# A change to a kernel

A Trainium2 kernel in raw Bass. Each change is traced through the code before it is run; then its result is given, and at the end why.

## The inputs

The reference program's inputs, by name, type and shape:

~~~text
L0_attn_x: float32 [8, 512, 128]
L0_attn_Wq: float32 [128, 1024]
L0_attn_Wk: float32 [128, 1024]
L0_attn_Wv: float32 [128, 1024]
L0_attn_pre_proj: float32 [16, 16]
L0_attn_post_proj: float32 [16, 16]
L0_attn_mem_k: float32 [16, 16, 64]
L0_attn_mem_v: float32 [16, 16, 64]
L0_attn_Wo: float32 [1024, 128]
L0_attn_bo: float32 [128]
L0_ffn_W1: float32 [8, 128, 256]
L0_ffn_b1: float32 [8, 256]
L0_ffn_W3: float32 [8, 128, 256]
L0_ffn_b3: float32 [8, 256]
L0_ffn_W2: float32 [8, 256, 128]
L0_ffn_b2: float32 [8, 128]
L0_ffn_Wg: float32 [128, 8]
L0_ffn_bg: float32 [8]
L0_ffn_Wf: float32 [128, 128]
L0_ffn_bf: float32 [128]
L1_attn_norm_w: float32 [128]
L1_attn_norm_b: float32 [128]
L1_attn_qkv_w: float32 [384, 128]
L1_attn_qkv_b: float32 [384]
L1_attn_proj_w: float32 [128, 128]
L1_attn_proj_b: float32 [128]
L1_ffn_Wr: float32 [128, 8]
L1_ffn_W1: float32 [8, 128, 512]
L1_ffn_b1: float32 [8, 512]
L1_ffn_W2: float32 [8, 512, 128]
L1_ffn_b2: float32 [8, 128]
~~~

## The kernel

This version passes the check below. Parts that the changes do not touch are left out, as marked.

~~~python
from contextlib import ExitStack
import numpy as np
import concourse.bass as bass
from concourse import mybir
F32 = mybir.dt.float32
F32R = mybir.dt.float32r
BF16 = mybir.dt.bfloat16
ALU = mybir.AluOpType
ACT = mybir.ActivationFunctionType
AX = mybir.AxisListType
P = 128
B, T, C = 8, 512, 128
NT = T // P
H, DH, NM = 16, 64, 16
HC = H * DH // P
NIT = H // 2
E0, HID0 = 8, 256
# ... lines 18 to 22 left out
KEYS = NM + T
UNITS = 2 * NT
MISCS = ("keys1", "values0", "h1_0", "h3_0", "values1", "h1_1", "h3_1", "keys0", "out0", "out1")
MISC = len(MISCS)
# ... lines 27 to 30 left out
class Signal:
    def __init__(self, sem, per_row, preset=0):
        self.sem, self.per_row, self.preset = sem, per_row, preset
    def at(self, b, n):
        return b * self.per_row + (n + self.preset)
def build(nc, x, Wq, Wk, Wv, pre, post, mem_k, mem_v, Wo, bo, W1, b1, W3, b3, W2, b2, Wg, bg, Wf, bf,
          norm_w, norm_b, qkv_w, qkv_b, proj_w, proj_b, Wr, V1, c1, V2, c2, out):
    with ExitStack() as ctx:
# ... lines 39 to 42 left out
        def sem(name):
            return ctx.enter_context(nc.semaphore(name))
        sc = ps("sc", [P, 4, 512])
        tr = ps("tr", [P, 512])
        sa = ps("sa", [P, 512])
        mb = ps("mb", [P, 2, 512])
        x_next = sb("x_next", [P, NT, C])
        mt_all = sb("mt_all", [P, NIT + 1, 2, C])
        n_all = sb("n_all", [P, NIT, 2, C])
        g_all = sb("g_all", [P, NIT + 1, 2, NM])
        r_all = sb("r_all", [P, 2, C])
        w13_all = sb("w13_all", [P, E0 + 1, 2, HID0])
        w2f = sb("w2f", [P, E0, 2, C])
        b1c = sb("b1c", [P, E0, 2])
        b3c = sb("b3c", [P, E0, 2])
        b2f = sb("b2f", [E0 + 1, C])
        wg = sb("wg", [P, E0])
        bg_b = sb("bg_b", [P, E0])
        bo_row = sb("bo_row", [1, 1, C])
        ones_row = sb("ones_row", [1, P])
        v1_all = sb("v1_all", [P, E1, HID1])
        v2_all = sb("v2_all", [P, E1, HM1, C])
        c1c = sb("c1c", [P, E1, HM1])
        c2_b = sb("c2_b", [CAP, E1, C])
        qkvT = sb("qkvT", [P, 3, C])
        qk_bias = sb("qk_bias", [P, 2, C])
        v_bias = sb("v_bias", [P, 1])
        projT = sb("projT", [P, C])
        pb_b = sb("pb_b", [P, C])
        wr = sb("wr", [P, E1])
        ident = sb("ident", [P, P])
        ident_h = sb("ident_h", [P, P], BF16)
        causal = sb("causal", [P, P], BF16)
        before = sb("before", [P, P], BF16)
        ones_h = sb("ones_h", [P, P], BF16)
        slot_no = sb("slot_no", [P, CAP])
        ties0 = sb("ties0", [P, E0, E0])
# ... lines 80 to 86 stand in the diff
        wvT = arena[:, 3072:4096].rearrange("p (c n) -> p c n", c=HC)
        scaled = arena[:, 4096:8192].rearrange("p (c k n) -> p c k n", c=HC, k=4)
        one_hot = arena[:, 0:2560].rearrange("p (t e s) -> p t e s", t=NT, e=E1)
# ... lines 90 to 97 left out
        xnT = sb("xnT", [P, T])
# ... lines 99 to 111 left out
        wv = sb("wv", [P, NT, 2, C])
        top8 = sb("top8", [P, 2, 8])
        nmax = sb("nmax", [P, 2])
        den = sb("den", [P, 2])
        rden = sb("rden", [P, 2])
        ex = sb("ex", [P, 2, KEYS])
        kept = sb("kept", [P, 2, KEYS])
        attn = sb("attn", [P, 2, T])
        attnT = sb("attnT", [P, 2, T])
        attn_mem = sb("attn_mem", [P, NT, H, NM])
        memT = sb("memT", [P, 2, T])
        h1 = sb("h1", [P, 2, T])
        hu = sb("hu", [P, 2, T])
        ht = sb("ht", [P, 2, T])
        hh = sb("hh", [P, 2, T])
        x1 = sb("x1", [P, NT, C])
        sg = hh[:, 0, :].rearrange("p (t c) -> p t c", t=NT)
        hn = xb
        hT = attnT[:, 0, :]
        qk = attn[:, :, :].rearrange("p a (t k c) -> p (a t) k c", t=2, k=2)
# ... lines 132 to 135 left out
        cmax = sb("cmax", [P, 1])
        csum = sb("csum", [P, 1])
        aT = attnT[:, 1, :]
        s1 = sb("s1", [P, NT, C])
        chosen = sb("chosen", [P, NT, E1], BF16)
        pos = sb("pos", [P, NT, E1])
# ... lines 142 to 153 stand in the diff
            return Signal(sem(name), per_row, preset)
        mt_ready = [sig("mt0_ready", NIT, 1), sig("mt1_ready", NIT, 1)]
        w13_ready = sig("w13_ready", NIT * 4, 4)
        g_ready = [sig("g0_ready", NIT, 1), sig("g1_ready", NIT)]
# ... lines 158 to 163 left out
        misc_free = [sig(f"misc_free{i}", NIT * MISC // 2, 1) for i in range(2)]
# ... lines 165 to 168 left out
        kept_ready = sig("kept_ready", NIT * UNITS, 2)
        rden_ready = sig("rden_ready", NIT * UNITS)
        attn_ready = sig("attn_ready", NIT * UNITS, 2)
        tr_ready = sig("tr_ready", NIT * UNITS, 2)
        attnT_ready = sig("attnT_ready", NIT * UNITS, 1)
        av_done = sig("av_done", NIT * UNITS, 2)
        th_ready = sig("th_ready", NIT * 2)
        hh_ready = sig("hh_ready", NIT * 2)
        mem_kept = sig("mem_kept", NIT * UNITS, 2)
# ... lines 178 to 222 left out
        out_ready = sig("out_ready", 1, 1)
        stored = Signal(sem("stored"), 16, 16)
        block = ctx.enter_context(nc.Block())
        def score_slot(u, t):
            n = NM + P * (t + 1)
            at = 0 if n <= 512 else 512 - NM - 256
            flat = sc[:, 2 * (u % 2):2 * (u % 2) + 2, :].rearrange("p a n -> p (a n)")
            return flat[:, at:at + n], n
        def bank(i):
            return sc[:, i, :]
        def misc_done(b, it, name):
            return misc_ready.sem, misc_ready.at(b, it * MISC + MISCS.index(name) + 1)
# ... lines 235 to 293 stand in the diff
            with sp.Fori(0, B - 1) as b:
                sp.wait_ge(x_taken.sem, x_taken.at(b, 1))
                sp.dma_start(x_next[:, :, :], x[bass.ds(b + 1, 1)].rearrange("o (t p) c -> p (o t) c", p=P)
                             ).then_inc(x_loaded.sem, 16)
                store(b, out[bass.ds(b, 1)].rearrange("o t c -> (o t) c"))
            sp.wait_ge(x_taken.sem, x_taken.at(B - 1, 1))
# ... lines 300 to 306 stand in the diff
            pool.memset(ident_h[:, :], 0.0)
            pool.memset(causal[:, :], 0.0)
            pool.memset(before[:, :], 1.0)
            pool.memset(ones_h[:, :], 1.0)
            pool.memset(ties0[:, :, :], 1.0)
            pool.memset(ties1[:, :, :], 1.0)
# ... lines 313 to 320 stand in the diff
            for m in (ident, ident_h):
                pool.affine_select(out=m[:, :], in_=m[:, :], compare_op=ALU.not_equal, fill=1.0,
                                   base=0, pattern=[[-1, P]], channel_multiplier=1)
            pool.affine_select(out=causal[:, :], in_=causal[:, :], compare_op=ALU.is_ge, fill=MASKED,
                               base=0, pattern=[[-1, P]], channel_multiplier=1)
            pool.affine_select(out=before[:, :], in_=before[:, :], compare_op=ALU.is_gt, fill=0.0,
                               base=0, pattern=[[1, P]], channel_multiplier=-1)
            pool.affine_select(out=ties0[:, :, :], in_=ties0[:, :, :], compare_op=ALU.is_gt, fill=0.0,
# ... lines 329 to 355 stand in the diff
                    pool.wait_ge(rden_ready.sem, rden_ready.at(b, n))
                    pool.wait_ge(tr_ready.sem, tr_ready.at(b, n - 2))
                    pool.nop(nofuse=True)
                    pool.tensor_scalar(attn[:, u % 2, 0:P * (t + 1)], kept[:, u % 2, NM:NM + P * (t + 1)],
                                       rden[:, u % 2:u % 2 + 1], 1.0, ALU.mult, ALU.mult
                                       ).then_inc(attn_ready.sem, 1)
# ... lines 362 to 365 left out
                def next_w13(it, side, m):
                    pool.wait_ge(*misc_done(b, it, ("h1_", "h3_")[side] + str(m)))
                    pool.nop(nofuse=True)
                    split([w_hl[:, i, side:side + 1, m * P:(m + 1) * P] for i in range(2)],
                          w13_all[:, bass.ds(it + 1, 1), side, m * P:(m + 1) * P]).then_inc(w13_ready.sem, 1)
                def step(it, first=False):
# ... lines 372 to 402 left out
                for t in range(NT):
                    pool.wait_ge(one_hot_ready.sem, one_hot_ready.at(b, t + 1))
                    ins = pool.tensor_tensor(weighted[:, t, :, :], one_hot[:, t, :, :],
                                             pr[:, t, :].unsqueeze(2).to_broadcast([P, E1, CAP]), ALU.mult)
                ins.then_inc(weighted_ready.sem, 1)
# ... lines 408 to 444 stand in the diff
                if bias is None:
                    ins = act.activation(dst, mb[:, n, :], ACT.Copy)
                else:
                    ins = act.activation(dst, mb[:, n, :], ACT.Identity, bias=bias)
                return ins
            def row_start(b):
                act.wait_ge(xnT_ps.sem, xnT_ps.at(b, 1))
                act.activation(xnT[:, :], tr[:, :], ACT.Copy).then_inc(xnT_ready.sem, 1)
                yield
                act.wait_ge(key0_ps.sem, key0_ps.at(b, 1))
                act.activation(k_hl[:, 0, 0, NM:KEYS], sa[:, :], ACT.Copy).then_inc(key0_high.sem, 1)
# ... lines 456 to 460 left out
                act.activation(gatesT[:, :], tr[0:E0 + 1, :], ACT.Copy).then_inc(gatesT_ready.sem, 1)
# ... lines 462 to 468 left out
            with act.Fori(0, B) as b:
# ... lines 470 to 485 left out
                def turned(it, u):
                    t, n = u % NT, it * UNITS + u + 1
                    act.wait_ge(rden_ready.sem, rden_ready.at(b, n))
                    act.activation(attn_mem[:, t, bass.ds(2 * it + u // NT, 1), :],
                                   kept[:, u % 2:u % 2 + 1, 0:NM], ACT.Copy, scale=rden[:, u % 2:u % 2 + 1]
                                   ).then_inc(mem_kept.sem, 1)
                    act.wait_ge(tr_ready.sem, tr_ready.at(b, n))
                    act.wait_ge(av_done.sem, av_done.at(b, n - 2))
                    act.activation(attnT[:, u % 2, 0:P * (t + 1)], tr[:, 0:P * (t + 1)], ACT.Copy
                                   ).then_inc(attnT_ready.sem, 1)
# ... lines 496 to 547 left out
                act.activation(cwT[:, :], tr[:, 0:C], ACT.Copy).then_inc(cwT_ready.sem, 1)
                act.wait_ge(aT_ps.sem, aT_ps.at(b, 1))
                act.activation(aT, bank(2), ACT.Copy).then_inc(aT_ready.sem, 1)
                for half in range(2):
                    act.wait_ge(buf_ps.sem, buf_ps.at(b, half + 1))
                    act.activation(bufT[:, 4 * half:4 * half + 4, :].rearrange("p e s -> p (e s)"),
                                   bank(half)[:, 0:4 * CAP], ACT.Copy).then_inc(buf_ready.sem, 1)
                start = row_start(b + 1)
                for e in range(E1):
# ... lines 557 to 562 left out
                    act.activation(backT[e], bank(2 + e % 2)[0:CAP, :], ACT.Copy).then_inc(back_ready.sem, 1)
                    if e in START_AT:
                        next(start)
                for half, z in enumerate((sa[:, 0:2 * C], bank(0)[:, 0:2 * C])):
                    act.wait_ge(comb_ps.sem, comb_ps.at(b, half + 1))
                    act.activation(sg[:, 2 * half:2 * half + 2, :].rearrange("p t c -> p (t c)"), z, ACT.Tanh, scale=0.5
# ... lines 569 to 617 stand in the diff
                dve.drain()
                for t in range(NT):
                    dve.bn_aggr(mv[:, t, :], stats[:, t, :])
                dve.drain()
                dve.tensor_scalar(veps[:, :], mv[:, :, 1], EPS, None, ALU.add).then_inc(var_ready.sem, 1)
            def normed(b, n, src, dst):
# ... lines 624 to 628 left out
            def softmax_top2(b, n, logits, bias, ties):
# ... lines 630 to 634 left out
                dve.drain()
                dve.tensor_reduce(red[:, :], lg[:, :, :], AX.X, ALU.max)
                dve.drain()
# ... lines 638 to 660 left out
            def gate(g, z):
                dve.scalar_tensor_tensor(out=g, in0=g, scalar=1.0, in1=z, op0=ALU.add, op1=ALU.mult)
                dve.drain()
            def gated(g, s, base, dst):
                dve.scalar_tensor_tensor(out=g, in0=g, scalar=0.5, in1=s, op0=ALU.mult, op1=ALU.mult)
                dve.drain()
                return dve.tensor_tensor(dst, g, base, ALU.add)
            def row_variance(b):
                dve.wait_ge(x_loaded.sem, x_loaded.at(b, 16))
                dve.tensor_copy(xb[:, :, :], x_next[:, :, :]).then_inc(x_taken.sem, 1)
                dve.drain()
                variance(xb)
            def row_gates(b):
                dve.wait_ge(xnT_ready.sem, xnT_ready.at(b, 1))
                dve.tensor_copy(x_hl[:, 0, :], xnT[:, :])
                dve.drain()
                dve.tensor_tensor(x_hl[:, 1, :], xnT[:, :], x_hl[:, 0, :], ALU.subtract).then_inc(xhl_ready.sem, 1)
                softmax_top2(b, 1, tr[:, 0:NT * E0].rearrange("p (t e) -> p t e", t=NT), bg_b, ties0)
                dve.tensor_tensor(gates[:, :, 0:E0], pr[:, :, :], rank[:, :, :], ALU.mult).then_inc(gates_ready.sem, 1)
                dve.wait_ge(key0_high.sem, key0_high.at(b, 1))
                dve.tensor_tensor(k_hl[:, 1, 0, NM:KEYS], sa[:, :], k_hl[:, 0, 0, NM:KEYS], ALU.subtract
# ... lines 682 to 687 stand in the diff
                dve.nop(nofuse=True)
                def top(it, u):
                    t, n = u % NT, it * UNITS + u + 1
                    src, w = score_slot(u, t)
                    dve.wait_ge(sc_ready.sem, sc_ready.at(b, n))
                    dve.nop(nofuse=True)
                    dve.max(top8[:, u % 2, :], src).then_inc(top_done.sem, 1)
# ... lines 695 to 697 left out
                def keep(it, u):
                    t, n = u % NT, it * UNITS + u + 1
                    src, w = score_slot(u, t)
                    dve.wait_ge(exp_done.sem, exp_done.at(b, n))
                    dve.wait_ge(attn_ready.sem, attn_ready.at(b, n - 2))
                    dve.wait_ge(mem_kept.sem, mem_kept.at(b, n - 2))
                    dve.scalar_tensor_tensor(out=kept[:, u % 2, 0:w], in0=src, scalar=top8[:, u % 2, 7:8],
                                             in1=ex[:, u % 2, 0:w], op0=ALU.is_ge, op1=ALU.mult,
                                             accum_out=den[:, u % 2:u % 2 + 1]).then_inc(kept_ready.sem, 1)
                    dve.wait_ge(kept_ready.sem, kept_ready.at(b, n))
# ... lines 708 to 809 left out
                dve.tensor_tensor(s1[:, :, :].rearrange("p t c -> p (t c)"), bank(3),
                                  s1[:, :, :].rearrange("p t c -> p (t c)"), ALU.add).then_inc(s1_ready.sem, 1)
# ... lines 812 to 815 left out
                for half in range(2):
                    dve.wait_ge(y_ps.sem, y_ps.at(b, half + 1))
# ... lines 818 to 821 left out
                dve.wait_ge(stored.sem, stored.at(b, 0))
                dve.nop(nofuse=True)
                for half, z in enumerate((sa[:, 0:2 * C], bank(0)[:, 0:2 * C])):
                    two = slice(2 * half, 2 * half + 2)
                    dve.wait_ge(gate_tanh.sem, gate_tanh.at(b, 2 + half))
                    gate(sg[:, two, :], z.rearrange("p (t c) -> p t c", t=2))
                    ins = gated(sg[:, two, :], s1[:, two, :], x1[:, two, :], y_out[:, two, :])
# ... lines 829 to 920 stand in the diff
                return ins
            def row_start(b):
                pe.wait_ge(xn_ready.sem, xn_ready.at(b, 1))
                turn(tr, xn).then_inc(xnT_ps.sem, 1)
# ... lines 925 to 949 left out
            with pe.Fori(0, B) as b:
# ... lines 951 to 993 left out
                def turned(it, u):
                    t, n = u % NT, it * UNITS + u + 1
                    pe.wait_ge(attn_ready.sem, attn_ready.at(b, n))
                    pe.wait_ge(attnT_ready.sem, attnT_ready.at(b, n - 1))
                    for j in range(t + 1):
                        ins = pe.transpose(tr[:, j * P:(j + 1) * P], attn[:, u % 2, j * P:(j + 1) * P], ident[:, :])
                    ins.then_inc(tr_ready.sem, 1)
# ... lines 1001 to 1143 left out
                def expert_down(e):
                    pe.wait_ge(hid_ready.sem, hid_ready.at(b, e + 1))
                    for m in range(HM1):
                        ins = pe.matmul(mb[0:CAP, e // 4, (e % 4) * C:(e % 4 + 1) * C], hid[:, e % 2, m, :],
                                        v2_all[:, e, m, :], start=(m == 0), stop=(m == HM1 - 1))
# ... lines 1149 to 1154 stand in the diff
                    expert_up(e)
                    back(e)
                    expert_down(e - 1)
# ... lines 1158 to 1163 left out
                for t in range(NT):
                    for e in range(E1):
                        ins = pe.matmul((sa, bank(0))[t // 2][:, t % 2 * C:(t % 2 + 1) * C],
                                        backT[e][:, t * P:(t + 1) * P], y_slots[:, e, :],
# ... lines 1168 to 1200 stand in the diff
    nc = bacc.Bacc("TRN2", target_bir_lowering=False, num_devices=1)
# ... lines 1202 to 1209 stand in the diff
    args.append(nc.dram_tensor("out", (B, T, C), F32, kind="ExternalOutput").ap())
    build(nc, *args)
    r = run_bass_kernel_spmd(nc, [arrays], core_ids=[0])
    return r.results[0]["out"]
~~~

## The check

Each version is built for the chip and then run in the instruction-level simulator with its race detector on. The run must end, and the outputs must be finite and agree with the reference within bounds. A version can fail by a data race, a semaphore race, a deadlock, NaN or inf, wrong values, a read of memory that it has not written, or a refusal by the build. The simulator fills memory that was never written with NaN and refuses most reads of bytes that still belong to an earlier tile.

## Change 1, to the kernel above

~~~diff
--- before.py
+++ after.py
@@ -80,7 +80,6 @@
         ties1 = sb("ties1", [P, E1, E1])
         neghalf = sb("neghalf", [P, NT])
         arena = sb("arena", [P, 8192])
-        wq_raw, wk_raw, wv_raw = (v1_all[:, 2 * i:2 * i + 2, :].rearrange("p a n -> p (a n)") for i in range(3))
         wo_sb = arena[:, 0:1024].rearrange("p (c n) -> p c n", c=HC)
         wqT = arena[:, 1024:2048].rearrange("p (c n) -> p c n", c=HC)
         wkT = arena[:, 2048:3072].rearrange("p (c n) -> p c n", c=HC)
@@ -142,12 +141,37 @@
         bufT = kept[:, :, :].rearrange("p a n -> p (a n)")[:, 0:E1 * CAP].rearrange("p (e s) -> p e s", e=E1)
         hid = ex[:, :, :].rearrange("p a n -> p (a n)")[:, 0:2 * HM1 * CAP].rearrange("p (a m s) -> p a m s", a=2, m=HM1)
         y_out = sb("y_out", [P, NT, C])
-        loaded_a = sem("loaded_a")
+        mem_k_diag = h1[:, :, :].rearrange("p a n -> p (a n)").rearrange("p (g j n) -> p g j n", g=2, j=4)
+        mem_kT = ht[:, 0, 0:HC * NM].rearrange("p (g j m) -> p g j m", g=2, j=4)
+        mem_vT = ht[:, 0, HC * NM:2 * HC * NM].rearrange("p (c m) -> p c m", c=HC)
+        pre_col = ht[:, 1, 0:HC * H].rearrange("p (c h) -> p c h", c=HC)
+        post_col = ht[:, 1, HC * H:2 * HC * H].rearrange("p (c h) -> p c h", c=HC)
+        pre_row = hu[:, 0, 0:2 * H].rearrange("p (g k) -> p g k", g=2)
+        same_slot = hu[:, 0, 2 * H:2 * H + NM]
+        pre_mix = hu[:, 1, :].rearrange("p (g k m) -> p g k m", g=2, k=H)
+        mem_qk = hh[:, 1, 0:2 * C]
+        wf = hh[:, 0, 0:C]
+        mem_scaled = [a[:, :, :].rearrange("p a n -> p (a n)")[:, 0:4 * H * NM].rearrange("p (c n) -> p c n", c=4)
+                      for a in (ex, kept)]
+        w2T = [a.rearrange("p (e m h) -> p e m h", e=4, m=2) for a in
+               (attn_mem[:, :, :, :].rearrange("p t h m -> p (t h m)"), memT[:, :, :].rearrange("p a n -> p (a n)"))]
+        b2T = xnT[:, 0:E0]
+        norm_w_col, norm_b_col = cmax, csum
+        loaded_m = sem("loaded_m")
+        loaded_n = sem("loaded_n")
+        loaded_s = sem("loaded_s")
         loaded_b = sem("loaded_b")
+        loaded_v = sem("loaded_v")
         consts = sem("consts")
+        chunk_ready = sem("chunk_ready")
+        chunk_read = Signal(sem("chunk_read"), 0, HC)
+        fold_copied = Signal(sem("fold_copied"), 0, 2)
+        diag_ready = sem("diag_ready")
+        mix_ready = sem("mix_ready")
+        mem_scaled_ready = sem("mem_scaled_ready")
         su_pe = sem("su_pe")
         su_act = sem("su_act")
-        su_dve = sem("su_dve")
+        su_done = sem("su_done")
         x_loaded = Signal(sem("x_loaded"), 16)
         x_taken = Signal(sem("x_taken"), 1)
         def sig(name, per_row, preset=0):
@@ -235,59 +259,52 @@
         def misc_left(b, it, name):
             n = MISCS.index(name)
             return misc_free[n % 2].sem, misc_free[n % 2].at(b, it * (MISC // 2) + n // 2 + 1)
-        N_A, N_B = 10, 23
+        G_COPIED, SU_COPIES, SU_BIASES = 2, 8, 9
+        N_M, N_N, N_S, N_B, N_V = 4, 14, 18, 4, 4
         @block.sync
         def _(sp):
-            sp.dma_start(wq_raw, Wq).then_inc(loaded_a, 16)
-            sp.dma_start(wk_raw, Wk).then_inc(loaded_a, 16)
-            sp.dma_start(wv_raw, Wv).then_inc(loaded_a, 16)
-            sp.dma_start(wo_sb, Wo.rearrange("(c p) n -> p c n", p=P)).then_inc(loaded_a, 16)
-            for a in range(2):
-                sp.dma_start((x1, s1)[a][0:NM, :, :].rearrange("m t c -> m (t c)").rearrange("m (h d) -> m h d", d=DH),
-                             mem_k[a * H // 2:(a + 1) * H // 2].rearrange("h m d -> m h d")).then_inc(loaded_a, 16)
-            sp.dma_start(wv[0:NM, :, :, :].rearrange("m t k c -> m (t k c)").rearrange("m (h d) -> m h d", d=DH),
-                         mem_v.rearrange("h m d -> m h d")).then_inc(loaded_a, 16)
-            sp.dma_start(kept[0:H, 0, 0:H], pre).then_inc(loaded_a, 16)
-            sp.dma_start(kept[0:H, 1, 0:H], post).then_inc(loaded_a, 16)
-            sp.dma_start(hh[:, 0, 0:C], Wf).then_inc(loaded_a, 16)
+            def row(a):
+                return a.rearrange("(a n) -> a n", a=1)
+            def column(a):
+                return a.rearrange("(p a) -> p a", a=1)
+            def heads_by_half(a, half):
+                return a.rearrange("(c two) k -> two c k", two=2)[half:half + 1].to_broadcast([DH, HC, H])
+            for dst, src in ((pre_col, pre), (wqT, Wq), (wkT, Wk)):
+                if dst is pre_col:
+                    for half in range(2):
+                        sp.dma_start(pre_col[half * DH:(half + 1) * DH], heads_by_half(src, half)).then_inc(loaded_m, 16)
+                else:
+                    sp.dma_start(dst, src).then_inc(loaded_m, 16)
+            sp.dma_start(ht[:, 0, 0:HC * NM].rearrange("p (c m) -> p c m", c=HC), mem_k).then_inc(loaded_n, 16)
+            for h in range(P // NM):
+                sp.dma_start(pre_row[h * NM:(h + 1) * NM], pre.rearrange("(g h) k -> h g k", g=2)[h:h + 1].to_broadcast(
+                    [NM, 2, H])).then_inc(loaded_n, 16)
+            for half in range(2):
+                sp.dma_start(post_col[half * DH:(half + 1) * DH], heads_by_half(post, half)).then_inc(loaded_n, 16)
+            sp.dma_start(wvT, Wv).then_inc(loaded_n, 16)
+            sp.dma_start(wo_sb, Wo.rearrange("(c p) n -> p c n", p=P)).then_inc(loaded_n, 16)
+            sp.dma_start(mem_vT, mem_v).then_inc(loaded_n, 16)
             sp.dma_start(x_next[:, :, :], x[0].rearrange("(t p) c -> p t c", p=P)).then_inc(x_loaded.sem, 16)
-            n = 0
-            def load(dst, src):
-                nonlocal n
-                sp.dma_start(dst, src).then_inc(loaded_b, 16)
-                n += 1
-            load(attn_mem[:, :, :, :].rearrange("p t h m -> p (t h m)").rearrange("p (e m o) -> p e m o", e=4, m=2),
-                 W2[0:4].rearrange("e (m p) o -> p e m o", p=P))
-            load(memT[:, :, :].rearrange("p a n -> p (a n)").rearrange("p (e m o) -> p e m o", e=4, m=2),
-                 W2[4:8].rearrange("e (m p) o -> p e m o", p=P))
-            load(w13_all[:, 0:E0, 0, :], W1.rearrange("e c h -> c e h"))
-            load(w13_all[:, 0:E0, 1, :], W3.rearrange("e c h -> c e h"))
-            load(w13_all[:, E0, 0, :], W1[0])
-            load(w13_all[:, E0, 1, :], W3[0])
-            load(hu[0:E0, 0, 0:C], b2)
-            load(b2f[E0:E0 + 1, :], bf.rearrange("(a n) -> a n", a=1))
-            load(wg[:, :], Wg)
-            load(bg_b[:, :], bg.rearrange("(a n) -> a n", a=1).partition_broadcast(P))
-            load(bo_row[:, 0, :], bo.rearrange("(a n) -> a n", a=1))
-            load(b1c[:, :, :], b1)
-            load(b3c[:, :, :], b3)
-            load(qk[:, 0:3, 0, :], qkv_w.rearrange("(a p) c -> p a c", p=P))
-            load(qk[:, 3, 0, :], proj_w)
-            load(cmax[:, :], norm_w.rearrange("(p a) -> p a", a=1))
-            load(csum[:, :], norm_b.rearrange("(p a) -> p a", a=1))
-            load(qk_bias[:, :, :].rearrange("p a c -> p (a c)"),
-                 qkv_b[0:2 * C].rearrange("(a n) -> a n", a=1).partition_broadcast(P))
-            load(v_bias[:, :], qkv_b[2 * C:3 * C].rearrange("(p a) -> p a", a=1))
-            load(pb_b[:, :], proj_b.rearrange("(a n) -> a n", a=1).partition_broadcast(P))
-            load(wr[:, :], Wr)
-            sp.wait_ge(su_act, 6)
-            load(v1_all[:, :, :], V1.rearrange("e c h -> c e h"))
-            load(v2_all[:, :, :, :], V2.rearrange("e (m p) c -> p e m c", p=P))
-            assert n == N_B
-            sp.dma_start(c1c[:, :, :], c1).then_inc(loaded_b, 16)
+            small = [(wf, Wf), (b2T, b2), (b2f[E0:E0 + 1, :], row(bf)), (wg[:, :], Wg),
+                     (bg_b[:, :], row(bg).partition_broadcast(P)), (bo_row[:, 0, :], row(bo)), (b1c[:, :, :], b1),
+                     (b3c[:, :, :], b3), (hT[:, 0:3 * C], qkv_w), (projT[:, :], proj_w),
+                     (norm_w_col[:, :], column(norm_w)), (norm_b_col[:, :], column(norm_b)),
+                     (qk_bias[:, :, :].rearrange("p a c -> p (a c)"), row(qkv_b[0:2 * C]).partition_broadcast(P)),
+                     (v_bias[:, :], column(qkv_b[2 * C:3 * C])), (pb_b[:, :], row(proj_b).partition_broadcast(P)),
+                     (wr[:, :], Wr)]
+            small += [(w2T[i].rearrange("p e m h -> p e (m h)"), W2[:, 4 * i:4 * i + 4, :]) for i in range(2)]
+            assert len(small) == N_S
+            for dst, src in small:
+                sp.dma_start(dst, src).then_inc(loaded_s, 16)
+            for i, w in enumerate((W1, W3)):
+                sp.dma_start(w13_all[:, 0:E0, i, :], w.rearrange("e c h -> c e h")).then_inc(loaded_b, 16)
+                sp.dma_start(w13_all[:, E0, i, :], w[0]).then_inc(loaded_b, 16)
+            sp.dma_start(v1_all[:, :, :], V1.rearrange("e c h -> c e h")).then_inc(loaded_v, 16)
+            sp.dma_start(v2_all[:, :, :, :], V2.rearrange("e (m p) c -> p e m c", p=P)).then_inc(loaded_v, 16)
+            sp.dma_start(c1c[:, :, :], c1).then_inc(loaded_v, 16)
             sp.dma_start(c2_b[:, :, :].rearrange("p e c -> p (e c)"),
                          c2.rearrange("e c -> (e c)").rearrange("(a n) -> a n", a=1).partition_broadcast(CAP)
-                         ).then_inc(loaded_b, 16)
+                         ).then_inc(loaded_v, 16)
             def store(b, row):
                 sp.wait_ge(out_ready.sem, out_ready.at(b, 1))
                 sp.dma_start(row.rearrange("(t p) c -> p t c", p=P), y_out[:, :, :]).then_inc(stored.sem, 16)
@@ -300,7 +317,6 @@
             sp.dma_start(x_next[:, :, :], x[0].rearrange("(t p) c -> p t c", p=P)).then_inc(x_loaded.sem, 16)
             store(B - 1, out[B - 1])
             sp.wait_ge(stored.sem, stored.at(B - 1, 16))
-        N_B += 2
         @block.gpsimd
         def _(pool):
             pool.memset(ident[:, :], 0.0)
@@ -313,8 +329,7 @@
             pool.memset(neghalf[:, :], -0.5)
             pool.memset(ones_row[:, :], 1.0)
             pool.memset(gates[:, :, :], 1.0)
-            pool.memset(ex[0:H, 0, 0:512], 0.0)
-            pool.memset(ex[0:H, 1, 0:512], 0.0)
+            pool.memset(h1[:, :, :], 0.0)
             pool.iota(slot_no[:, :], pattern=[[1, CAP]], base=0, channel_multiplier=0,
                       allow_small_or_imprecise_dtypes=True)
             pool.drain()
@@ -329,27 +344,31 @@
                                base=0, pattern=[[-1, E0], [1, E0]], channel_multiplier=0)
             pool.affine_select(out=ties1[:, :, :], in_=ties1[:, :, :], compare_op=ALU.is_gt, fill=0.0,
                                base=0, pattern=[[1, E1], [-1, E1]], channel_multiplier=0)
-            for half in range(2):
-                sel = ex[0:H, half, 0:512].rearrange("h (c two d) -> h c two d", c=4, two=2)
-                pool.affine_select(out=sel, in_=sel, compare_op=ALU.not_equal, fill=1.0, base=-8 * half,
-                                   pattern=[[-2, 4], [-1, 2], [0, DH]], channel_multiplier=1)
             pool.drain()
             pool.memset(neghalf[:, :], -0.5).then_inc(consts, 1)
-            pool.wait_ge(su_dve, SU_DVE)
-            pool.wait_ge(su_act, SU_ACT)
-            pool.wait_ge(loaded_b, 16 * N_B)
+            pool.wait_ge(loaded_n, 16 * N_N)
+            for c in range(HC):
+                ins = pool.tensor_tensor(
+                    mem_scaled[c // 4][:, c % 4, :].rearrange("p (h m) -> p h m", h=H),
+                    mem_vT[:, c, :].unsqueeze(1).to_broadcast([P, H, NM]),
+                    post_col[:, c, :].unsqueeze(2).to_broadcast([P, H, NM]), ALU.mult)
+            ins.then_inc(mem_scaled_ready, 1)
             def split(dst, src):
                 pool.tensor_copy(dst[0], src)
                 pool.drain()
                 return pool.tensor_tensor(dst[1], src, dst[0], ALU.subtract)
+            pool.wait_ge(fold_copied.sem, fold_copied.at(0, 1))
             for k in range(2):
                 split([m_hl[:, i, k, :] for i in range(2)], mt_all[:, 0, k, :]).then_inc(mt_ready[k].sem, 1)
+            pool.wait_ge(loaded_b, 16 * N_B)
             split([w_hl[:, i, :, :] for i in range(2)], w13_all[:, 0, :, :]).then_inc(w13_ready.sem, 4)
+            pool.wait_ge(su_act, G_COPIED)
             split([k_hl[:, i, 0, 0:NM] for i in range(2)], g_all[:, 0, 0, :]).then_inc(g_ready[0].sem, 1)
             def root(b, n):
                 pool.wait_ge(var_ready.sem, var_ready.at(b, n))
                 pool.tensor_tensor(rstd[:, :], veps[:, :], neghalf[:, :], ALU.pow).then_inc(rstd_ready.sem, 1)
             root(0, 1)
+            pool.wait_ge(su_done, 1)
             with pool.Fori(0, B) as b:
                 def normalise(it, u):
                     t, n = u % NT, it * UNITS + u + 1
@@ -408,37 +427,30 @@
                 root(b + 1, 1)
         @block.scalar
         def _(act):
-            step = [0]
-            def setup_copy(dst, src, pe_stage, scale=None):
-                act.wait_ge(su_pe, pe_stage)
-                ins = act.activation(dst, src, ACT.Copy, scale=1.0 if scale is None else scale)
-                step[0] += 1
-                ins.then_inc(su_act, 1)
-            stages = SetupStages()
-            for w, dst in ((0, wqT), (1, wkT), (2, wvT)):
-                for half in range(2):
-                    setup_copy(dst[:, 4 * half:4 * half + 4, :],
-                               bank(2 * (w % 2) + half).rearrange("p (c n) -> p c n", c=4), stages.turned(w, half))
-            setup_copy(h1[:, 0, 0:HC * NM], mb[:, 0, 0:HC * NM], stages.memk)
-            setup_copy(h1[:, 1, 0:HC * NM], mb[:, 1, 0:HC * NM], stages.memv)
-            setup_copy(ht[0:H, 0, 0:H], tr[0:H, 0:H], stages.postT)
-            setup_copy(ht[:, 1, 0:2 * HC * H], sa[:, 0:2 * HC * H], stages.cols)
-            for q in range(4):
-                setup_copy(mt_all[:, 2 * q:2 * q + 2, :, :].rearrange("p a k c -> p (a k c)"), bank(q % 2), stages.fold(q))
-                setup_copy(g_all[:, 2 * q:2 * q + 2, :, :].rearrange("p a k m -> p (a k m)"),
-                           bank(2 + q % 2)[:, 0:4 * NM], stages.fold(q))
-            for q in range(4):
-                setup_copy(n_all[:, 2 * q:2 * q + 2, :, :].rearrange("p a k c -> p (a k c)"), bank(q % 2),
-                           stages.fold(4 + q))
-            setup_copy(r_all[:, :, :].rearrange("p a c -> p (a c)"), bank(2)[:, 0:2 * C], stages.memr)
-            for q in range(4):
-                setup_copy(h1[:, q % 2, :], mb[:, q % 2, :], stages.w2turned(q))
-                setup_copy(w2f[:, 2 * q:2 * q + 2, :, :].rearrange("p e m c -> p (e m c)"), bank(q % 2),
-                           stages.w2folded(q), scale=0.5)
-            setup_copy(xnT[:, 0:E0], tr[:, 0:E0], stages.b2turned)
-            setup_copy(b2f[0:E0, :], bank(2)[0:E0, 0:C], stages.b2folded)
-            setup_copy(hT, bank(3), stages.qkvturned)
-            assert step[0] == SU_ACT
+            def copied(dst, src, stage, scale=1.0):
+                act.wait_ge(su_pe, stage)
+                act.activation(dst, src, ACT.Copy, scale=scale).then_inc(su_act, 1)
+            def folds(first, dst):
+                with act.Fori(0, 2) as i:
+                    for j in range(2):
+                        act.wait_ge(chunk_read.sem, (2 * HC) * i + ((first + j + 2) * HC))
+                        act.activation(dst[:, bass.ds(4 * i + 2 * j, 2), :, :].rearrange("p a k c -> p (a k c)"),
+                                       bank(j), ACT.Copy).then_inc(fold_copied.sem, 1)
+            act.wait_ge(consts, 1)
+            act.wait_ge(loaded_n, 16 * N_N)
+            for half in range(2):
+                for j in range(4):
+                    rows, at = slice(half * DH, (half + 1) * DH), (2 * j + half) * NM
+                    ins = act.activation(mem_k_diag[rows, :, j, at:at + NM], mem_kT[rows, :, j, :], ACT.Copy)
+            ins.then_inc(diag_ready, 1)
+            folds(0, mt_all)
+            copied(mem_qk, bank(2)[:, 0:2 * C], 1)
+            copied(g_all[:, 0:NIT, :, :].rearrange("p a k m -> p (a k m)"), bank(3)[:, 0:H * NM], G_COPIED)
+            folds(4, n_all)
+            copied(r_all[:, :, :].rearrange("p a c -> p (a c)"), bank(2)[:, 0:2 * C], 3)
+            for q, src in enumerate((mb[:, 0, :], mb[:, 1, :], tr[:, :], sa[:, :])):
+                copied(w2f[:, 2 * q:2 * q + 2, :, :].rearrange("p e m c -> p (e m c)"), src, 4 + q, scale=0.5)
+            copied(b2f[0:E0, :], bank(3)[0:E0, 0:C], 8)
             def evacuate(b, it, name, dst, bias=None):
                 act.wait_ge(*misc_done(b, it, name))
                 n = MISCS.index(name) % 2
@@ -569,49 +581,32 @@
                                    ).then_inc(gate_tanh.sem, 1)
         @block.vector
         def _(dve):
-            stages = SetupStages()
-            pre_col = ht[:, 1, 0:HC * H].rearrange("p (c h) -> p c h", c=HC)
-            post_col = ht[:, 1, HC * H:2 * HC * H].rearrange("p (c h) -> p c h", c=HC)
-            dve.wait_ge(su_act, stages.act_cols)
-            dve.wait_ge(loaded_a, 16 * N_A)
-            for q in range(4):
-                if q:
-                    dve.wait_ge(su_pe, stages.fold(q - 1))
-                for k in range(4):
-                    col = pre_col[:, :, 4 * q + k:4 * q + k + 1].to_broadcast([P, HC, C])
-                    ins = dve.scalar_tensor_tensor(out=scaled[:, :, k, :], in0=wqT, scalar=float(DH) ** -0.5,
-                                                   in1=col, op0=ALU.mult, op1=ALU.mult)
-                ins.then_inc(su_dve, 1)
-            for q in range(4):
-                dve.wait_ge(su_pe, stages.fold(3 + q))
-                for k in range(4):
-                    col = post_col[:, :, 4 * q + k:4 * q + k + 1].to_broadcast([P, HC, C])
-                    ins = dve.tensor_tensor(scaled[:, :, k, :], wo_sb, col, ALU.mult)
-                ins.then_inc(su_dve, 1)
-            dve.wait_ge(su_pe, stages.fold(7))
-            mem_scaled = scaled[:, :, :, :].rearrange("p c k n -> p c (k n)")[:, :, 0:H * NM].rearrange(
-                "p c (h m) -> p c h m", h=H)
-            memvT = h1[:, 1, 0:HC * NM].rearrange("p (c m) -> p c m", c=HC)
-            for c in range(HC):
-                ins = dve.tensor_tensor(mem_scaled[:, c, :, :], memvT[:, c, :].unsqueeze(1).to_broadcast([P, H, NM]),
-                                        post_col[:, c, :].unsqueeze(2).to_broadcast([P, H, NM]), ALU.mult)
-            ins.then_inc(su_dve, 1)
-            dve.wait_ge(su_pe, stages.biases)
-            dve.wait_ge(su_act, SU_ACT)
-            dve.wait_ge(loaded_b, 16 * N_B)
-            dve.tensor_tensor(qk_bias[:, :, :].rearrange("p a c -> p (a c)"), bank(0)[:, 0:2 * C],
-                              qk_bias[:, :, :].rearrange("p a c -> p (a c)"), ALU.add)
-            dve.tensor_tensor(v_bias[:, :], bank(1)[:, 0:1], v_bias[:, :], ALU.add)
-            dve.tensor_scalar(qkvT[:, :, :].rearrange("p a c -> p (a c)"), hT[:, 0:3 * C], cmax[:, 0:1], None, ALU.mult)
-            dve.tensor_copy(projT[:, :], hT[:, 3 * C:4 * C])
-            dve.tensor_copy(mt_all[:, NIT, :, :], mt_all[:, 0, :, :])
-            dve.tensor_copy(g_all[:, NIT, :, :], g_all[:, 0, :, :])
+            for s in (chunk_read, fold_copied):
+                dve.memset(den[:, 0:1], 0.0).then_inc(s.sem, s.preset)
+                dve.drain()
+            dve.wait_ge(loaded_m, 16 * N_M)
+            dve.tensor_scalar(pre_col, pre_col, float(DH) ** -0.5, None, ALU.mult)
             dve.drain()
-            for s in (misc_free[0], misc_free[1], kept_ready, attn_ready, tr_ready, attnT_ready, av_done,
-                      mem_kept, out_ready, stored):
-                dve.memset(den[:, 0:1], 0.0).then_inc(s.sem, s.preset)
-                dve.drain()
-            dve.memset(den[:, 1:2], 0.0).then_inc(su_dve, 1)
+            def scale_chunks(first, src, col):
+                with dve.Fori(0, 2) as i:
+                    for j in range(2):
+                        for c in range(HC):
+                            dve.wait_ge(chunk_read.sem, (2 * HC) * i + ((first + j) * HC + c + 1))
+                            dve.nop(nofuse=True)
+                            dve.tensor_tensor(scaled[:, c, :, :], src[:, c, :].unsqueeze(1).to_broadcast([P, 4, C]),
+                                              col[:, c, bass.ds(8 * i + 4 * j, 4)].unsqueeze(2).to_broadcast([P, 4, C]),
+                                              ALU.mult).then_inc(chunk_ready, 1)
+            scale_chunks(0, wqT, pre_col)
+            dve.wait_ge(consts, 1)
+            dve.wait_ge(loaded_n, 16 * N_N)
+            dve.tensor_reduce(same_slot, ident[:, :].rearrange("p (h m) -> p m h", m=NM), AX.X, ALU.add)
+            dve.drain()
+            for g in range(2):
+                ins = dve.scalar_tensor_tensor(out=pre_mix[:, g, :, :], in0=pre_row[:, g, :].unsqueeze(2).to_broadcast([P, H, NM]),
+                                               scalar=float(DH) ** -0.5,
+                                               in1=same_slot.unsqueeze(1).to_broadcast([P, H, NM]), op0=ALU.mult, op1=ALU.mult)
+            ins.then_inc(mix_ready, 1)
+            scale_chunks(4, wo_sb, post_col)
             def variance(src):
                 for t in range(NT):
                     dve.bn_stats(stats[:, t, :], src[:, t, :])
@@ -682,6 +677,20 @@
                                   ).then_inc(key0_ready.sem, 1)
             row_variance(0)
             normed(0, 1, xb, xn)
+            dve.wait_ge(su_pe, SU_BIASES)
+            dve.wait_ge(su_act, SU_COPIES)
+            dve.tensor_tensor(qk_bias[:, :, :].rearrange("p a c -> p (a c)"), bank(0)[:, 0:2 * C],
+                              qk_bias[:, :, :].rearrange("p a c -> p (a c)"), ALU.add)
+            dve.tensor_tensor(v_bias[:, :], bank(1)[:, 0:1], v_bias[:, :], ALU.add)
+            dve.tensor_scalar(qkvT[:, :, :].rearrange("p a c -> p (a c)"), hT[:, 0:3 * C], norm_w_col[:, 0:1], None, ALU.mult)
+            dve.tensor_copy(mt_all[:, NIT, :, :], mt_all[:, 0, :, :])
+            dve.tensor_copy(g_all[:, NIT, :, :], g_all[:, 0, :, :])
+            dve.drain()
+            for s in (misc_free[0], misc_free[1], kept_ready, attn_ready, tr_ready, attnT_ready, av_done,
+                      mem_kept, out_ready, stored):
+                dve.memset(den[:, 0:1], 0.0).then_inc(s.sem, s.preset)
+                dve.drain()
+            dve.memset(den[:, 1:2], 0.0).then_inc(su_done, 1)
             row_gates(0)
             with dve.Fori(0, B) as b:
                 dve.wait_ge(facc_ready.sem, facc_ready.at(b, 1))
@@ -829,92 +838,47 @@
                 ins.then_inc(out_ready.sem, 1)
         @block.tensor
         def _(pe):
-            stages = SetupStages()
-            pe.wait_ge(consts, 1)
-            pe.wait_ge(loaded_a, 16 * N_A)
-            count = [0]
-            def done(ins, expected):
-                count[0] += 1
-                assert count[0] == expected, (count[0], expected)
-                ins.then_inc(su_pe, 1)
-            for w, raw in ((0, wq_raw), (1, wk_raw), (2, wv_raw)):
-                if w == 2:
-                    pe.wait_ge(su_act, 2)
-                for half in range(2):
-                    for j in range(4):
-                        c = 4 * half + j
-                        ins = pe.transpose(bank(2 * (w % 2) + half)[:, j * P:(j + 1) * P], raw[:, c * P:(c + 1) * P],
-                                           ident[:, :])
-                    done(ins, stages.turned(w, half))
-            mk = [a[0:NM, :, :].rearrange("m t c -> m (t c)") for a in (x1, s1)]
-            mv_flat = wv[0:NM, :, :, :].rearrange("m t k c -> m (t k c)")
-            for c in range(HC):
-                ins = pe.transpose(mb[:, 0, c * NM:(c + 1) * NM], mk[c // 4][:, (c % 4) * P:(c % 4 + 1) * P],
-                                   ident[0:NM, 0:NM])
-            done(ins, stages.memk)
-            for c in range(HC):
-                ins = pe.transpose(mb[:, 1, c * NM:(c + 1) * NM], mv_flat[:, c * P:(c + 1) * P], ident[0:NM, 0:NM])
-            done(ins, stages.memv)
-            done(pe.transpose(tr[0:H, 0:H], kept[0:H, 1, 0:H], ident[0:H, 0:H]), stages.postT)
-            pe.wait_ge(su_act, stages.act_postT)
-            for c in range(HC):
-                sel = ex[0:H, c // 4, (c % 4) * P:(c % 4 + 1) * P]
-                pe.matmul(sa[:, c * H:(c + 1) * H], sel, kept[0:H, 0, 0:H], start=True, stop=True)
-                ins = pe.matmul(sa[:, (HC + c) * H:(HC + c + 1) * H], sel, ht[0:H, 0, 0:H], start=True, stop=True)
-            done(ins, stages.cols)
-            pe.wait_ge(su_act, stages.act_cols)
-            for q in range(4):
-                pe.wait_ge(su_dve, q + 1)
-                if q >= 2:
-                    pe.wait_ge(su_act, stages.act_fold(q - 2))
-                for c in range(HC):
-                    ins = pe.matmul(bank(q % 2), wkT[:, c, :], scaled[:, c, :, :].rearrange("p k n -> p (k n)"),
-                                    start=(c == 0), stop=(c == HC - 1))
-                for k in range(4):
-                    for c in range(HC):
-                        ins = pe.matmul(bank(2 + q % 2)[:, k * NM:(k + 1) * NM], scaled[:, c, k, :],
-                                        h1[:, 0, c * NM:(c + 1) * NM], start=(c == 0), stop=(c == HC - 1))
-                done(ins, stages.fold(q))
-            for q in range(4):
-                pe.wait_ge(su_dve, 4 + q + 1)
-                pe.wait_ge(su_act, stages.act_fold(2 + q))
-                for c in range(HC):
-                    ins = pe.matmul(bank(q % 2), wvT[:, c, :], scaled[:, c, :, :].rearrange("p k n -> p (k n)"),
-                                    start=(c == 0), stop=(c == HC - 1))
-                done(ins, stages.fold(4 + q))
-            pe.wait_ge(su_dve, 9)
-            mem_scaled = scaled[:, :, :, :].rearrange("p c k n -> p c (k n)")
+            def folds(first, lhsT):
+                with pe.Fori(0, 2) as i:
+                    for j in range(2):
+                        pe.wait_ge(fold_copied.sem, 2 * i + (first + j + 1))
+                        for c in range(HC):
+                            pe.wait_ge(chunk_ready, (2 * HC) * i + ((first + j) * HC + c + 1))
+                            ins = pe.matmul(bank(j), lhsT[:, c, :], scaled[:, c, :, :].rearrange("p k n -> p (k n)"),
+                                            start=(c == 0), stop=(c == HC - 1))
+                            ins.then_inc(chunk_read.sem, 1)
+            folds(0, wkT)
+            pe.wait_ge(diag_ready, 1)
+            for g in range(2):
+                for j in range(4):
+                    ins = pe.matmul(bank(2)[:, g * C:(g + 1) * C], mem_k_diag[:, g, j, :], wqT[:, 4 * g + j, :],
+                                    start=(j == 0), stop=(j == 3))
+            ins.then_inc(su_pe, 1)
+            pe.wait_ge(mix_ready, 1)
+            pe.wait_ge(su_act, 1)
+            for g in range(2):
+                ins = pe.matmul(bank(3)[:, 0:H * NM], mem_qk[:, g * C:(g + 1) * C],
+                                pre_mix[:, g, :, :].rearrange("p k m -> p (k m)"), start=(g == 0), stop=(g == 1))
+            ins.then_inc(su_pe, 1)
+            folds(4, wvT)
+            pe.wait_ge(mem_scaled_ready, 1)
             for g in range(2):
                 for c in range(HC):
-                    ins = pe.matmul(bank(2)[:, g * C:(g + 1) * C], mem_scaled[:, c, g * P:(g + 1) * P], wo_sb[:, c, :],
-                                    start=(c == 0), stop=(c == HC - 1))
-            done(ins, stages.memr)
-            pe.wait_ge(loaded_b, 16 * N_B)
-            pe.wait_ge(su_act, stages.act_memr)
-            for q in range(4):
-                w2raw = (attn_mem[:, :, :, :].rearrange("p t h m -> p (t h m)") if q < 2
-                         else memT[:, :, :].rearrange("p a n -> p (a n)"))
-                if q >= 2:
-                    pe.wait_ge(su_act, stages.act_w2(q - 2))
+                    ins = pe.matmul(bank(2)[:, g * C:(g + 1) * C], mem_scaled[c // 4][:, c % 4, g * P:(g + 1) * P],
+                                    wo_sb[:, c, :], start=(c == 0), stop=(c == HC - 1))
+            ins.then_inc(su_pe, 1)
+            pe.wait_ge(loaded_s, 16 * N_S)
+            for q, dst in enumerate((mb[:, 0, :], mb[:, 1, :], tr[:, :], sa[:, :])):
                 for j in range(4):
-                    at = ((q % 2) * 4 + j) * C
-                    ins = pe.transpose(mb[:, q % 2, j * P:(j + 1) * P], w2raw[:, at:at + C], ident[:, :])
-                done(ins, stages.w2turned(q))
-                pe.wait_ge(su_act, stages.act_w2(q) - 1)
-                for j in range(4):
-                    ins = pe.matmul(bank(q % 2)[:, j * C:(j + 1) * C], h1[:, q % 2, j * P:(j + 1) * P], hh[:, 0, 0:C],
+                    ins = pe.matmul(dst[:, j * C:(j + 1) * C], w2T[q // 2][:, 2 * (q % 2) + j // 2, j % 2, :], wf,
                                     start=True, stop=True)
-                done(ins, stages.w2folded(q))
-            done(pe.transpose(tr[:, 0:E0], hu[0:E0, 0, 0:C], ident[0:E0, 0:E0]), stages.b2turned)
-            pe.wait_ge(su_act, stages.act_b2turned)
-            done(pe.matmul(bank(2)[0:E0, 0:C], xnT[:, 0:E0], hh[:, 0, 0:C], start=True, stop=True), stages.b2folded)
-            for a in range(4):
-                ins = pe.transpose(bank(3)[:, a * P:(a + 1) * P], qk[:, a, 0, :], ident[:, :])
-            done(ins, stages.qkvturned)
-            pe.wait_ge(su_act, SU_ACT)
-            pe.matmul(bank(0)[:, 0:2 * C], csum[:, 0:1].to_broadcast([P, P]), hT[:, 0:2 * C], start=True, stop=True)
-            done(pe.matmul(bank(1)[:, 0:1], hT[:, 2 * C:3 * C], csum[:, 0:1], start=True, stop=True), stages.biases)
-            pe.wait_ge(su_dve, SU_DVE)
+                ins.then_inc(su_pe, 1)
+            pe.wait_ge(su_act, G_COPIED)
+            pe.matmul(bank(3)[0:E0, 0:C], b2T, wf, start=True, stop=True).then_inc(su_pe, 1)
+            pe.wait_ge(fold_copied.sem, fold_copied.at(0, 8))
+            pe.matmul(bank(0)[:, 0:2 * C], norm_b_col[:, 0:1].to_broadcast([P, P]), hT[:, 0:2 * C], start=True, stop=True)
+            pe.matmul(bank(1)[:, 0:1], hT[:, 2 * C:3 * C], norm_b_col[:, 0:1], start=True, stop=True).then_inc(su_pe, 1)
+            pe.wait_ge(su_done, 1)
             def turn(dst_bank, src):
                 for t in range(NT):
                     ins = pe.transpose(dst_bank[:, t * P:(t + 1) * P], src[:, t, :], ident[:, :])
@@ -1149,6 +1113,7 @@
                     if e % 4 == 3:
                         ins.then_inc(y_ps.sem, 1)
                 start = row_start(b + 1)
+                pe.wait_ge(loaded_v, 16 * N_V)
                 expert_up(0)
                 back(0)
                 for e in range(1, E1):
@@ -1168,33 +1133,15 @@
                                         start=(e == 0), stop=(e == E1 - 1))
                     if t % 2:
                         ins.then_inc(comb_ps.sem, 1)
-class SetupStages:
-    memk, memv, postT, cols = 7, 8, 9, 10
-    act_postT, act_cols = 9, 10
-    memr = 19
-    b2turned, b2folded, qkvturned, biases = 28, 29, 30, 31
-    act_memr = 23
-    act_b2turned = 32
-    def turned(self, w, half):
-        return 2 * w + half + 1
-    def fold(self, q):
-        return 11 + q
-    def act_fold(self, q):
-        return 10 + 2 * (q + 1) if q < 4 else 18 + (q - 3)
-    def w2turned(self, q):
-        return 20 + 2 * q
-    def w2folded(self, q):
-        return 21 + 2 * q
-    def act_w2(self, q):
-        return 23 + 2 * (q + 1)
-SU_ACT = 34
-SU_DVE = 10
 _INS = ["L0_attn_x", "L0_attn_Wq", "L0_attn_Wk", "L0_attn_Wv", "L0_attn_pre_proj", "L0_attn_post_proj",
         "L0_attn_mem_k", "L0_attn_mem_v", "L0_attn_Wo", "L0_attn_bo", "L0_ffn_W1", "L0_ffn_b1", "L0_ffn_W3",
         "L0_ffn_b3", "L0_ffn_W2", "L0_ffn_b2", "L0_ffn_Wg", "L0_ffn_bg", "L0_ffn_Wf", "L0_ffn_bf",
         "L1_attn_norm_w", "L1_attn_norm_b", "L1_attn_qkv_w", "L1_attn_qkv_b", "L1_attn_proj_w",
         "L1_attn_proj_b", "L1_ffn_Wr", "L1_ffn_W1", "L1_ffn_b1", "L1_ffn_W2", "L1_ffn_b2"]
-_BY_PARTITION = ("L0_ffn_b1", "L0_ffn_b3", "L1_ffn_b1")
+_BY_CHUNK = ("L0_ffn_b1", "L0_ffn_b3", "L1_ffn_b1")
+_ROWS_OF_HEADS = ("L0_attn_Wq", "L0_attn_Wk", "L0_attn_Wv")
+_MEMORY = ("L0_attn_mem_k", "L0_attn_mem_v")
+_TURNED = ("L0_attn_post_proj", "L0_ffn_b2", "L1_attn_qkv_w", "L1_attn_proj_w")
 def kernel(**inputs):
     import concourse.bacc as bacc
     from concourse.bass_utils import run_bass_kernel_spmd
@@ -1202,8 +1149,16 @@
     arrays, args = {}, []
     for name in _INS:
         a = np.asarray(inputs[name])
-        if name in _BY_PARTITION:
+        if name in _BY_CHUNK:
             a = a.reshape(a.shape[0], -1, P).transpose(2, 0, 1)
+        elif name in _ROWS_OF_HEADS:
+            a = a.T.reshape(HC, P, C).transpose(1, 0, 2)
+        elif name in _MEMORY:
+            a = a.reshape(HC, 2, NM, DH).transpose(1, 3, 0, 2).reshape(P, HC, NM)
+        elif name in _TURNED:
+            a = a.T
+        elif name == "L0_ffn_W2":
+            a = a.transpose(2, 0, 1)
         a = np.ascontiguousarray(a)
         arrays[name] = a
         args.append(nc.dram_tensor(name, a.shape, mybir.dt.from_np(a.dtype), kind="ExternalInput").ap())
~~~

### Trace

1. Hunks in order.
- The raw Wq/Wk/Wv views on `v1_all` go.
- Setup views appear on `h1`, `ht`, `hu`, `hh`, `ex`, `kept`, `attn_mem`, `memT`, `xnT`, `cmax`, `csum`.
- Load semaphores become m/n/s/b/v. New ones are `chunk_ready`, `chunk_read` (preset 8), `fold_copied` (preset 2), `diag_ready`, `mix_ready`, `mem_scaled_ready`, `su_done`.
- SP loads pre-transposed inputs.
- Pool drops the selectors, clears `h1` and computes `mem_scaled`.
- ACT and PE setup become two-trip loops plus nine PE stages and eight ACT stages.
- DVE scales chunk by chunk, and `row_variance(0)`/`normed(0)` move before the bias step.
- PE waits on `loaded_v` in the row loop.
- The host transposes inputs.

2. Load counts.
- loaded_m: two `pre_col` halves, wqT and wkT make 4 = N_M.
- loaded_n: mem_k 1, pre_row 128/16 = 8, post_col 2, wvT, wo_sb, mem_vT make 14 = N_N.
- `small`: 16 entries plus 2 for W2 make 18, and an assert agrees.
- loaded_b: 2×2 = 4. loaded_v: V1, V2, c1, c2 = 4.
- Every wait asks for the full 16 × count, which the Trainium skill's DMA page requires before all data can be taken as landed. No partial total is used.

3. View sizes.
- `mem_k_diag` is 2·4·128 = 1024 words, all of h1.
- ht row 0 holds 128 + 128 and row 1 holds 128 + 128.
- hu row 0 holds 32 + 16; `pre_mix` is 2·16·16 = 512.
- `mem_scaled` takes 4·256 = 1024 of 1056 in each of ex and kept.
- w2T takes 1024 each of attn_mem (4·16·16) and memT.
- Setup buffers do not overlap: `wf` is hh row 0, `mem_qk` is hh row 1. All base tensors are declared before these lines.

4. Does the chunk handshake count correctly? Let fold f = first+2i+j. DVE waits chunk_read ≥ 8f+c+1.
- f=0: 1..8, met by the preset of 8.
- f=1, c=0: 9, which is PE's first read of chunk 0.
- f=4, c=0: 33, which is fold 3 chunk 0.
- f=7, c=7: 64 = 8+56, the end of fold 6.
- PE waits chunk_ready ≥ 8f+c+1, from 1 through 64, and DVE gives exactly 64 increments.

Each overwrite of `scaled[:, c]` thus follows the preceding read of it. The increment sits on the matmul itself, and the TensorE page says matmuls complete in program order.

5. Bank reuse. PE waits fold_copied ≥ f+1.
- f=0 and f=1 need 1 and 2, met by the preset.
- f=2 needs 3, fold 0 copied. f=7 needs 8, fold 5 copied.
- ACT waits chunk_read ≥ 8f+16: 16 at f=0, 48 at f=4, 72 at f=7, which is preset 8 plus 8(f+1).

Banks 0 and 1 are never written while being copied.

6. Can the preset be confused with a real increment? Both presets come from DVE before its first `chunk_ready`. PE cannot increment chunk_read before that chunk_ready, and ACT cannot increment fold_copied before chunk_read reaches 16. Pool's `fold_copied.at(0, 1)` is 3, so it needs ACT's first copy, which holds `mt_all[:, 0:2]`; Pool reads only index 0.

7. Fold contents. Heads are `ds(8i+4j, 4)` and the destination is `ds(4i+2j, 2)`. (i,j) = (0,0), (0,1), (1,0), (1,1) give heads 0, 4, 8, 12 and pairs 0, 2, 4, 6. The last slice ends at 8, inside NIT. `pre_col` is multiplied by 1/8 once, followed by a drain. `post_col` is not scaled, as before.

8. Host layouts.
- Wq.T reshaped to (8,128,C) and transposed gives `[p, c, n]`, the former transpose's result.
- Memory: p = two·64+d, c, m gives head 2c+two.
- `heads_by_half` gives row 2c+half on that half's 64 partitions, as the removed selector did. post is transposed on the host, matching the removed `postT`.
- W2 becomes (C,E,256). At q=3, j=3: w2T[1], local expert 3, m=1, so expert 7, and w2f index 7. At q=0, j=0: expert 0.
- b2.T, qkv_w.T and proj_w.T replace their PE transposes.

9. Does the new g agree? Diagonal rows are n'=(2j+half)·16+m with chunk 4g+j, so head 8g+n'//16. `pre_row[h·16+m, g, k]` is pre[8g+h, k]. `same_slot[p, m']` sums ident over h, giving 1 when p%16 = m'. The second product sums over head for equal m and carries 1/8 once. This equals the old sum. Output is 16·16 = 256 columns, the size of `g_all[:, 0:8]`. Off-diagonal words of h1 are zeroed by Pool before `consts`, and ACT waits for it.

10. PE/ACT stage numbers. su_pe: qk 1, g 2, memr 3, w2 4–7, b2 8, biases 9. su_act: qk 1, g 2, r 3, w2 4–7, b2f 8. Waits match SU_BIASES = 9, SU_COPIES = 8, G_COPIED = 2. Bank 2 is reused for memr after su_act ≥ 1; bank 3 for b2 after ≥ 2; bank 0/1 for biases after fold_copied 10 = 2+8. mb, tr and sa have no earlier setup writer.

11. Is there a cycle? Pool reaches consts with no wait. ACT needs consts and loaded_n, then folds. PE's g needs mix_ready, which DVE gives after scale_chunks(0), and su_act 1. DVE then needs PE folds 3 to 6; PE folds(4) needs ACT, whose g copy needs only su_pe 2. DVE's normed needs Pool's root, which sits before Pool's `su_done` wait and after fold 0, loaded_b and su_act 2. mem_scaled needs only loaded_n. No loop closes.

12. Moved DVE work. `row_variance(0)` now writes xb, and normed writes xn, while PE may read arena, ex, kept, attn_mem, memT, xnT and attnT. The declarations of xb and xn, and perhaps other arena views, are left out; no printed alias joins them to setup data. Likewise m_hl, w_hl and k_hl are now written during setup, and their declarations are not printed. This remains the open risk.

13. Removed waits. PE no longer waits consts before using ident, but its first transpose follows `su_done`, which DVE gives after its own consts wait. ACT's row loop starts from PE's xnT_ps, after su_done. kept is rewritten by DVE after su_pe 9; ex after PE scores. hT and norm columns are read by DVE after PE's loaded_s wait. v1 is first read in `expert_up(0)` and v2 in `expert_down(0)`, both after `loaded_v`; the printed c2_b path follows y_ps. The reader of c1c is left out.

14. Operand legality. ACT diagonal copies start at 0 or 64 on both sides. DVE pairs both start at partition 0, so the Trainium skill's quadrant warning does not apply. Pool touches SBUF only. `same_slot` is drained before `pre_mix`. Dynamic `bass.ds` slices and Fori waits have the form used in the row loop.

15. No printed fault is found. The riskiest new access is DVE overwriting `scaled[:, c]` under PE's reads, closed by `dve.wait_ge(chunk_read.sem, (2 * HC) * i + ((first + j) * HC + c + 1))`. The remaining doubt is an unprinted alias of xb, xn or the split buffers. The forecast is a pass.

Verdict before the run: it passes the check (chance of passing: 85 in 100).

### Result

The version passed the check.

## Why change 1 passed

A near version failed with a data race:

~~~text
RaceCondition: Serialization hazard (Pool instruction with Q7 core 4 writing SBUF partitions 64-79 then Pool instruction with Q7 core 0 writing SBUF partitions 64-79): the earlier instruction is Pool instruction #24 and engine Pool is only synchronized with Pool instructions through #23 when the current instruction issues; two Q7 cores both reading, or both writing, the same 16 SBUF partitions at the same time can corrupt data and hang the Pool engine (seen on trn2 hardware). Make the Pool engine wait for the earlier instruction's completion before it issues the current one.
Earlier instruction:
[cut]
~~~

From that version to this one:

~~~diff
--- before.py
+++ after.py
@@ -348,9 +348,4 @@
             pool.memset(neghalf[:, :], -0.5).then_inc(consts, 1)
             pool.wait_ge(loaded_n, 16 * N_N)
-            for half in range(2):
-                for j in range(4):
-                    rows, at = slice(half * DH, (half + 1) * DH), (2 * j + half) * NM
-                    ins = pool.tensor_copy(mem_k_diag[rows, :, j, at:at + NM], mem_kT[rows, :, j, :])
-            ins.then_inc(diag_ready, 1)
             for c in range(HC):
                 ins = pool.tensor_tensor(
@@ -442,4 +437,11 @@
                         act.activation(dst[:, bass.ds(4 * i + 2 * j, 2), :, :].rearrange("p a k c -> p (a k c)"),
                                        bank(j), ACT.Copy).then_inc(fold_copied.sem, 1)
+            act.wait_ge(consts, 1)
+            act.wait_ge(loaded_n, 16 * N_N)
+            for half in range(2):
+                for j in range(4):
+                    rows, at = slice(half * DH, (half + 1) * DH), (2 * j + half) * NM
+                    ins = act.activation(mem_k_diag[rows, :, j, at:at + NM], mem_kT[rows, :, j, :], ACT.Copy)
+            ins.then_inc(diag_ready, 1)
             folds(0, mt_all)
             copied(mem_qk, bank(2)[:, 0:2 * C], 1)
~~~

The place that could most easily have broken is the fill of `mem_k_diag`, whose eight copies work on half the partitions: `rows` starts at 0 for `half` 0 and at 64 for `half` 1. The near version issued them as `pool.tensor_copy`, right after full-width Pool work.

The message names the rule. Q7 cores are counted from the operand's start partition, so a write starting at 0 gives partitions 64-79 to core 4, and one starting at 64 gives them to core 0. Nothing made Pool wait for instruction #24. That is likely `pool.memset(neghalf[:, :], -0.5)`, full width, issued after the last drain, and the later one likely the first copy of `half` 1. The GPSIMD page agrees that consecutive Pool instructions are no barrier between cores.

The passing version issues the copies as `act.activation(mem_k_diag[rows, :, j, at:at + NM], mem_kT[rows, :, j, :], ACT.Copy)`. ScalarE has no Q7 cores, and the printed Pool setup operands all start at partition 0, which keeps each core on its own 16 partitions. `act.wait_ge(consts, 1)` holds the copies behind Pool's clear of `h1`, `act.wait_ge(loaded_n, 16 * N_N)` behind the load of `mem_kT`, and `diag_ready` on the last copy holds PE back.

The trace in hindsight. The forecast was right. Steps 4 to 6 carried it: the chunk handshake recounts to 33 at fold 4, 64 at fold 7 and 72 for ACT's last copy. Step 9 closed the order of clear and diagonal fill. Step 14 checked the partition starts of the ACT and DVE operands but said of Pool only "Pool touches SBUF only"; it never asked which Q7 core serves which partitions, the hazard the near version hit. Steps 12 and 13 left the declarations of `xb` and `xn` and the `c1c` reader open; the simulator pass shows no fault there in that run and settles nothing about the chip.

To carry over. When setup work on a partition subrange is placed on Pool next to full-width Pool instructions, compare the operands' start partitions and look for a completion wait or drain between any two that differ.
